# A change to a kernel

A Trainium2 kernel in raw Bass. Each change is traced through the code before it is run; then its result is given, and at the end why.

## The inputs

From the reference program:

~~~python
kernel_name = 'mk_gnn_preln_d2_gnn_r64_388e84'
~~~

The reference program's inputs, by name, type and shape:

~~~text
x: float32 [50000, 256]
src: int32 [12500]
dst: int32 [12500]
edge_attr_64: float32 [12500, 64]
edge_weight: float32 [12500]
L0_gnn_ln_g: float32 [256]
L0_gnn_ln_b: float32 [256]
L0_gnn_Wq: float32 [256, 256]
L0_gnn_bq: float32 [256]
L0_gnn_Wk: float32 [256, 256]
L0_gnn_bk: float32 [256]
L0_gnn_Wv: float32 [256, 256]
L0_gnn_bv: float32 [256]
L0_gnn_Wo: float32 [256, 256]
L0_gnn_bo: float32 [256]
L0_gnn_Wdk: float32 [256, 64]
L0_gnn_bdk: float32 [256]
L0_gnn_Wdv: float32 [256, 64]
L0_gnn_bdv: float32 [256]
L1_gnn_W: float32 [256, 256]
L1_gnn_b: float32 [256]
L1_gnn_W1: float32 [256, 256]
L1_gnn_b1: float32 [256]
L1_gnn_W2: float32 [256, 256]
L1_gnn_b2: float32 [256]
~~~

## The kernel

This version passes the check below. Parts that the changes do not touch are left out, as marked.

~~~python
from contextlib import ExitStack
import concourse.bass as bass
from concourse import mybir
P = 128
D = 256
R = 64
N = 50000
E = 12500
KC = D // P
EC = -(-E // P)
ET = E - (EC - 1) * P
G = 4
# ... lines 13 to 15 left out
COLS = NG * G
SLOTS = -(-2 * E // P) * P
# ... lines 18 to 23 stand in the diff
EPS = 1e-5
PI = 3.14159265358979
# ... lines 26 to 28 left out
I32 = mybir.dt.int32
ALU = mybir.AluOpType
ACT = mybir.ActivationFunctionType
class Step:
    def __init__(self, off, reg=None, unroll=1):
        self.off, self.reg, self.unroll = off, reg, unroll
    def back(self, n):
        return Step(self.off - n, self.reg, self.unroll)
    def within(self, count):
        return self.reg is not None or 0 <= self.off < count
    def past(self, n):
        return self.reg is not None or self.off >= n
    def value(self, add=0, times=1):
        if self.reg is None:
            return (self.off + add) * times
# ... lines 44 to 49 stand in the diff
        return self.reg * (times * (self.unroll // ring)) + times * (self.off // ring + add)
def run_steps(eng, count, depth, unroll, warm, body):
    first = -(-(depth + warm) // unroll)
    last = (count - 1) // unroll
    for s in range(first * unroll):
        body(Step(s))
    with eng.Fori(first, last) as reg:
        for u in range(unroll):
            body(Step(u, reg, unroll))
    for s in range(last * unroll, count + depth):
        body(Step(s))
def build(nc, x, src, dst, edge_attr, edge_weight, ln_g, ln_b, Wq, bq, Wk, bk, Wv, bv, Wo, bo,
          Wdk, bdk, Wdv, bdv, W, b, W1, b1, W2, b2, out):
    ctx = ExitStack()
    with ctx:
        def sb(name, shape, dt=F32):
            return ctx.enter_context(nc.sbuf_tensor(name, shape, dt))
        def ring(name, n, shape, dt=F32):
            return [sb(f"{name}{i}", shape, dt) for i in range(n)]
        def sem(name):
            return ctx.enter_context(nc.semaphore(name))
        def sems(name, n):
            return [sem(f"{name}_{i}") for i in range(n)]
        sums = nc.dram_tensor("sums_dram", (ROWS, 2 * D), F32).ap()
        halves = sums.rearrange("r (h d) -> (r h) d", h=2)
        table = nc.dram_tensor("table_dram", (P * COLS, 2), F32).ap()
        bank = ctx.enter_context(nc.psum_tensor("bank", [P, 8, 512], F32))
        identity = sb("identity", [P, P])
        lower = sb("lower", [P, P])
        upper = sb("upper", [P, P])
        ones = sb("ones", [P, P])
# ... lines 81 to 87 stand in the diff
        early, late = [0], [0]
        def place(taken, shape, dt=F32):
            width = 1
            for n in shape[1:]:
                width *= n
# ... lines 93 to 104 left out
        def temp(shape, dt=F32):
# ... lines 106 to 125 left out
        bias3 = sb("bias3", [3, 4 * D], BF16)
        e_rows = temp([EC, 3, P])
        e_rowf = temp([EC, 2, P])
# ... lines 129 to 140 stand in the diff
        cut = sb("cut", [P, EC])
        ew_part = [temp([P, EC]) for _ in range(3)]
        ew_low = [temp([P, EC], BF16) for _ in range(3)]
        ends_d = sb("ends_d", [P, EC, 2])
        dump_f = sb("dump_f", [P, 1])
        dump2_f = sb("dump2_f", [P, 1])
# ... lines 147 to 161 left out
        s_ld, s_ldw, s_rows = sem("s_ld"), sem("s_ldw"), sem("s_rows")
        s_const, s_dve, s_pre_pe = sem("s_const"), sem("s_dve"), sem("s_pre_pe")
        s_fill, s_table = sem("s_fill"), sem("s_table")
        s_hot, s_hotmm, s_pass = sem("s_hot"), sem("s_hotmm"), sem("s_pass")
        s_fillrow, s_tab_sb, s_cos, s_zero = sem("s_fillrow"), sem("s_tab_sb"), sem("s_cos"), sem("s_zero")
        s_deg, s_rsq = sem("s_deg"), sem("s_rsq")
        s_endsf, s_scan, s_turned, s_ready = sem("s_endsf"), sem("s_scan"), sem("s_turned"), sem("s_ready")
# ... lines 169 to 189 stand in the diff
        KD = ring("kd_", 2, [P, D])
        junk = sb("junk", [P, D])
        junk_e = sb("junk_e", [P, P])
        at = ring("at_", 2, [P, 1])
        sa = ring("sa_", 2, [P, 1])
        aa = ring("aa_", 2, [P, 1])
        EQ = ring("eq_", 2, [P, P])
# ... lines 197 to 217 stand in the diff
        EN = ring("en_", 2, [P, P])
        nr = ring("nr_", 2, [P, 1])
        nr2 = ring("nr2_", 2, [P, 1])
        n_ic, n_row, n_c0, n_tab, n_sc = sem("n_ic"), sems("n_row", 4), sems("n_c0", 2), sems("n_tab", 2), sem("n_sc")
        (n_x1, n_st, n_mv, n_ve, n_rs, n_nb, n_h, n_eq, n_cnt, n_nr, n_nr2, n_en, n_fst, n_dif, n_idx, n_U, n_UB) = [
            sem("n_" + n) for n in "x1 st mv ve rs nb h eq cnt nr nr2 en fst dif idx U UB".split()]
# ... lines 224 to 236 left out
        b_mv = ring("b_mv_", 2, [P, G, 2])
        b_mvh = ring("b_mvh_", 2, [P, G, 2])
        b_ve, b_rs, b_nb = (ring(f"b_{n}_", 2, [P, G, 1]) for n in ("ve", "rs", "nb"))
        b_veh, b_rsh, b_rsd, b_nbh = (ring(f"b_{n}_", 2, [P, G, 1]) for n in ("veh", "rsh", "rsd", "nbh"))
# ... lines 241 to 245 left out
        def pass_on(eng, *waits):
            for s, v in waits:
                eng.wait_ge(s, v)
            if not all(isinstance(v, int) for _, v in waits):
                eng.sem_inc(s_pass)
        block = ctx.enter_context(nc.Block())
        @block.sync
        def _(sp):
            sp.wait_ge(s_zero, 1)
            full = (EC - 1) * P
            for i, t in enumerate((src, dst, edge_weight)):
                to = e_rows[:, i, :] if t.dtype == F32 else e_rows[:, i, :].bitcast(I32)
# ... lines 258 to 278 left out
            to = sums.rearrange("(p k r) d -> p k (r d)", p=P, r=FILL)
# ... lines 280 to 284 left out
            def load_edges(s):
                k = s
                if k.within(EC):
                    n = k.off if k.reg is None else None
                    rows = ET if n == EC - 1 else P
# ... lines 290 to 299 left out
            def load_src(s):
                k = s
                if k.within(EC):
                    n = k.off if k.reg is None else None
                    rows = ET if n == EC - 1 else P
# ... lines 305 to 331 left out
        def _(pool):
            c = [0]
            def link(ins):
                c[0] += 1
                ins.then_inc(s_const, 1)
                pool.wait_ge(s_const, c[0])
# ... lines 338 to 344 left out
            link(pool.iota(edge_no[:, :], [[P, EC]], base=0, channel_multiplier=1))
            link(pool.iota(iota_i[:, :], [[1, COLS]], base=0, channel_multiplier=0))
# ... lines 347 to 353 stand in the diff
            last_entry = pool.to_reg(P * COLS - 1)
# ... lines 355 to 409 stand in the diff
                if k.within(EC):
                    w = [(n_UB, k.value(1)), (n_idx, k.value(1))]
# ... lines 412 to 424 stand in the diff
                    if k.past(2):
                        w += [(n_x1, k.value(-1)), (n_nr, k.value(-1)), (n_dif, k.value(-1))]
                    pass_on(pool, *w)
                    pool.indirect_dma_start(C0[k.slot(2)][:, :], None, halves,
                                            bass.IndirectOffsetOnAxis(ic[k.slot(2)][:, 0:1], 0),
                                            bounds_check=last_half, oob_is_err=True).then_inc(n_c0[k.slot(2)], 16)
                    pool.indirect_dma_start(tab_s[k.slot(2)][:, :], None, table,
                                            bass.IndirectOffsetOnAxis(ic[k.slot(2)][:, 1:2], 0),
                                            bounds_check=last_entry, oob_is_err=True).then_inc(n_tab[k.slot(2)], 16)
            run_steps(pool, EC, 3, 4, 4, messages2)
            pool.wait_ge(n_sc, 16 * EC)
# ... lines 436 to 443 stand in the diff
                                                bass.IndirectOffsetOnAxis(bi[k.slot(2)][:, j:j + 1], 0),
                                                bounds_check=last_row, oob_is_err=True
                                                ).then_inc(g_cg[k.slot(3)], 16)
                if k.within(NG):
                    w = [(g_bi, k.value(1))]
                    if k.past(3):
                        w.append((g_ag, k.value(-2)))
                    pass_on(pool, *w)
# ... lines 452 to 459 stand in the diff
        @block.vector
        def _(dve):
            c = [0]
            def link(ins):
                c[0] += 1
                ins.then_inc(s_dve, 1)
                dve.wait_ge(s_dve, c[0])
            dve.memset(e_rows[:, :, :], 0.0).then_inc(s_zero, 1)
# ... lines 468 to 474 stand in the diff
            link(dve.tensor_copy(dump_f[:, :], dump_i[:, :]))
            link(dve.tensor_scalar(dump2_f[:, :], dump_f[:, :], 1.0, None, ALU.add))
            link(dve.tensor_scalar(valid[:, :], edge_no[:, :], float(E), None, ALU.is_lt))
# ... lines 478 to 485 left out
            dve.tensor_copy(e_rowf[:, :, :], e_rows[:, 0:2, :].bitcast(I32)).then_inc(s_endsf, 1)
# ... lines 487 to 508 left out
            def col(t, k, i=None):
                if i is not None:
                    return t[:, bass.ds(k.value(0), 1), i]
                at0 = t[:, bass.ds(k.value(0), 1)]
                return at0 if len(t.shape) == 2 else at0.rearrange("p a b -> p (a b)")
            def hot(s):
# ... lines 515 to 518 left out
                for i in range(2):
                    dve.tensor_scalar(hot_p[q][:, i, :], iota_p[:, :], col(pkey, k, i), None, ALU.is_equal)
                    last = dve.tensor_scalar(hot_c[q][:, i, :], iota_c[:, :], col(ckey, k, i), None, ALU.is_equal)
                for i in range(3):
                    last = dve.tensor_scalar(hot_p[q][:, 2 + i, :], iota_p[:, :], col(pkey, k, 1), col(ew_part[i], k),
# ... lines 524 to 565 left out
            dve.tensor_copy(wd_t[0:R, :], bank[0:R, 2, :]).then_inc(s_turned, 1)
# ... lines 567 to 576 left out
            for i in (1, 2):
                link(dve.scalar_tensor_tensor(rest3[:, :], piece[i][:, :], pick3[:, i:i + 1], rest3[:, :], ALU.mult,
                                              ALU.add))
            link(dve.tensor_copy(bias3[:, :], rest3[:, :]))
            dve.wait_ge(s_pre_pe, 10)
# ... lines 582 to 599 stand in the diff
                    dve.tensor_tensor(KD[q][:, :], bank[:, 2 + q, 0:D], DS[q][:, 0:D], ALU.mult).then_inc(m_kd, 1)
# ... lines 601 to 677 stand in the diff
                if k.within(EC):
                    w = []
                    if k.past(2):
                        w = [(n_c0[k.slot(2)], k.back(2).turns(2)), (n_tab[k.slot(2)], k.back(2).turns(2))]
                    pass_on(dve, *w)
                    dve.tensor_copy(ic[k.slot(2)][:, 0:1], col(ends_d, k, 0))
                    dve.tensor_copy(ic[k.slot(2)][:, 1:2], col(at_i, k, 1)).then_inc(n_ic, 1)
                a = s.back(1)
                q = a.slot(2)
                if a.within(EC):
# ... lines 688 to 691 left out
                    dve.tensor_tensor(X1e[q][:, :], kept[:, bass.ds(a.value(0), 1), :].rearrange("p a d -> p (a d)"),
                                      C0[q][:, :], ALU.add).then_inc(n_x1, 1)
# ... lines 694 to 697 left out
                    dve.bn_stats(st[q][:, 0, :], X1e[q][:, :]).then_inc(n_st, 1)
                    pass_on(dve, (n_tab[q], a.turns(2)))
# ... lines 700 to 713 stand in the diff
                        dve.wait_ge(n_U, a.value(-1))
                    dve.tensor_scalar(EN[q][:, :], EQ[q][:, :], nr2[q][:, 0:1], None, ALU.mult).then_inc(n_en, 1)
                    dve.wait_ge(n_fst, a.value(1))
# ... lines 717 to 723 stand in the diff
                                             rs[q][:, 0:1, :], ALU.mult, ALU.mult).then_inc(n_nb, 1)
            run_steps(dve, EC, 1, 4, 4, messages2)
# ... lines 726 to 728 left out
            def nodes(s):
                k = s.back(FIN)
                if k.within(NG):
                    if k.past(2):
                        dve.wait_ge(g_out[k.slot(2)], k.back(2).turns(2))
                    dve.wait_ge(g_m2, k.value(1))
                    dve.tensor_tensor(OUT[k.slot(2)], X1[k.slot(6)],
                                      bank[:, 4:6, :].rearrange("p a b -> p (a b)"), ALU.add).then_inc(g_fin, 1)
                k = s
                if k.within(NG):
                    dve.wait_ge(g_x[k.slot(3)], k.turns(3))
# ... lines 740 to 743 left out
                    if k.past(2):
                        w = [(g_cg[k.back(2).slot(3)], k.back(2).turns(3, 16 * G))]
                    pass_on(dve, *w)
                    dve.tensor_copy(bi[k.slot(2)][:, :], slot_i[:, bass.ds(k.value(0, G), G)]).then_inc(g_bi, 1)
                    pass_on(dve, (g_st, k.value(1)))
# ... lines 749 to 754 stand in the diff
                    dve.wait_ge(g_h, r.value(1))
                    dve.tensor_tensor(X1[r.slot(6)], X[r.slot(3)], H[q], ALU.add).then_inc(g_xh, 1)
                if k.within(NG):
                    dve.wait_ge(g_rs, k.value(1))
                    dve.scalar_tensor_tensor(b_nb[k.slot(2)][:, :, :], b_mv[k.slot(2)][:, :, 0:1], -1.0,
                                             b_rs[k.slot(2)][:, :, :], ALU.mult, ALU.mult).then_inc(g_nb, 1)
                if r.within(NG):
                    dve.wait_ge(g_xh, r.value(1))
                    dve.wait_ge(g_cg[r.slot(3)], r.turns(3, 16 * G))
                    dve.tensor_tensor(X1[r.slot(6)].rearrange("p (j d) -> p j d", j=G),
                                      X1[r.slot(6)].rearrange("p (j d) -> p j d", j=G),
                                      CG[r.slot(3)][:, :, 0:D], ALU.add).then_inc(g_x1, 1)
                    dve.wait_ge(g_x1, r.value(1))
                    for j in range(G):
                        ins = dve.bn_stats(b_sth[q][:, j, :], X1[r.slot(6)][:, j * D:(j + 1) * D])
                    ins.then_inc(g_sth, 1)
                    pass_on(dve, (g_sth, r.value(1)))
# ... lines 772 to 777 stand in the diff
                    if k.past(2):
                        dve.wait_ge(g_T, k.value(-1))
                    dve.tensor_tensor(AG[k.slot(2)].rearrange("p (j d) -> p j d", j=G),
                                      H1[k.slot(2)].rearrange("p (j d) -> p j d", j=G),
                                      CG[k.slot(3)][:, :, D:2 * D], ALU.add).then_inc(g_ag, 1)
                if r.within(NG):
                    pass_on(dve, (g_rsh, r.value(1)))
                    dve.tensor_tensor(b_rsd[q][:, :, 0], b_rsh[q][:, :, 0],
                                      dinv2[:, bass.ds(r.value(0, G), G)], ALU.mult).then_inc(g_rsd, 1)
                    dve.wait_ge(g_rsd, r.value(1))
                    dve.scalar_tensor_tensor(b_nbh[q][:, :, :], b_mvh[q][:, :, 0:1], -1.0,
                                             b_rsd[q][:, :, :], ALU.mult, ALU.mult).then_inc(g_nbh, 1)
            run_steps(dve, NG, FIN, 6, 6, nodes)
        @block.scalar
        def _(act):
            act.wait_ge(s_cos, 1)
# ... lines 794 to 807 stand in the diff
                        act.wait_ge(m_sc, k.value(-3, 16))
# ... lines 809 to 843 stand in the diff
                    act.wait_ge(n_U, k.value(1))
                    if k.past(4):
                        act.wait_ge(n_sc, k.value(-3, 16))
                    act.activation(UB[k.slot(4)][:, :], bank[:, k.slot(2), 0:D], ACT.Copy).then_inc(n_UB, 1)
                k = s.back(1)
                if k.within(EC):
# ... lines 850 to 852 left out
                    act.activation(H1e[k.slot(2)][:, :], X1e[k.slot(2)][:, :], ACT.Relu, bias=nb[k.slot(2)][:, 0, :],
                                   scale=rs[k.slot(2)][:, 0, :]).then_inc(n_h, 1)
            run_steps(act, EC, 2, 4, 4, messages2)
            def nodes(s):
# ... lines 857 to 874 left out
                if k.within(NG):
# ... lines 876 to 878 left out
                    for c in range(KC):
                        ins = act.activation(rT[k.slot(2)][:, c * GN:(c + 1) * GN], bank[:, 2 + c, :], ACT.Relu,
                                             bias=b01_col[:, c:c + 1])
                    ins.then_inc(g_rT, 1)
                k = s.back(1)
                if k.within(NG):
# ... lines 885 to 887 left out
                    for j in range(G):
                        ins = act.activation(H1[k.slot(2)][:, j * D:(j + 1) * D], X1[k.slot(6)][:, j * D:(j + 1) * D],
                                             ACT.Relu, bias=b_nbh[k.slot(2)][:, j, :],
                                             scale=b_rsd[k.slot(2)][:, j, :])
# ... lines 892 to 894 left out
        def _(pe):
# ... lines 896 to 902 left out
            def hot(s):
# ... lines 904 to 906 left out
                first, last = k.reg is None and k.off == 0, k.reg is None and k.off == EC - 1
# ... lines 908 to 947 left out
                    ins = pe.matmul(bank[:, 3, m:m + 1], w1_raw[:, k, m * P:(m + 1) * P], b0_col[:, k:k + 1],
                                    start=(k == 0), stop=(k == KC - 1))
# ... lines 950 to 956 stand in the diff
                    if k.past(1):
                        pe.wait_ge(m_zT, k.value(0))
                        pe.wait_ge(m_aT, k.value(0))
                    for i in range(2):
                        for c in range(KC):
# ... lines 962 to 968 stand in the diff
                    if k.past(1):
                        pe.wait_ge(m_ds, k.value(0))
                    pe.matmul(bank[:, 1, :], aT[q][:, :], wd_t[:, :], start=True, stop=True).then_inc(m_D, 1)
                    pe.wait_ge(m_zT, k.value(1))
                    if k.past(2):
                        pe.wait_ge(m_msg, k.value(-1))
# ... lines 975 to 978 left out
                    if k.past(1):
                        pe.wait_ge(m_at, k.value(0))
                    pe.matmul(bank[:, 4, 0:D], ones3[:, :], bias3[:, 0:D], start=True, stop=False)
                    for c in range(KC):
# ... lines 983 to 989 stand in the diff
                    if k.past(1):
                        pe.wait_ge(m_ST, k.value(0))
                    for c in range(KC):
# ... lines 993 to 999 stand in the diff
                        pe.wait_ge(m_UB, k.value(0))
                    for c in range(KC):
# ... lines 1002 to 1008 stand in the diff
                    q = k.slot(2)
# ... lines 1010 to 1015 left out
            def nodes(s):
# ... lines 1017 to 1038 left out
                if k.within(NG):
# ... lines 1040 to 1042 left out
                    for j in range(G):
                        to = bank[:, 4 + j // 2, (j % 2) * D:(j % 2 + 1) * D]
# ... lines 1045 to 1053 left out
def kernel(**inputs):
# ... lines 1055 to 1059 left out
    for name in _INS:
        a = np.ascontiguousarray(inputs[name])
        arrays[f"in_{name}_dram"] = a
        args.append(nc.dram_tensor(f"in_{name}_dram", a.shape, mybir.dt.from_np(a.dtype), kind="ExternalInput").ap())
    args.append(nc.dram_tensor("out_0_dram", (N, D), F32, kind="ExternalOutput").ap())
# ... lines 1065 to 1067 left out
~~~

## The check

Each version is built for the chip and then run in the instruction-level simulator with its race detector on. The run must end, and the outputs must be finite and agree with the reference within bounds. A version can fail by a data race, a semaphore race, a deadlock, NaN or inf, wrong values, a read of memory that it has not written, or a refusal by the build. The simulator fills memory that was never written with NaN and refuses most reads of bytes that still belong to an earlier tile.

## Change 1, to the kernel above

~~~diff
--- before.py
+++ after.py
@@ -18,6 +18,7 @@
 SPARE = 8
 IDLE0 = SLOTS
 DUMP0 = IDLE0 + SPARE * P
+MESSAGE_STEPS = 11
 FILL = 4
 ROWS = -(-(DUMP0 + P) // (FILL * P)) * FILL * P
 CUTOFF = 5.0
@@ -44,6 +45,8 @@
         return self.reg * (self.unroll * times) + (self.off + add) * times
     def slot(self, ring):
         return self.off % ring
+    def pair(self):
+        return self.off // 2 % 2
     def turns(self, ring, times=16, add=1):
         if self.reg is None:
             return times * (self.off // ring + add)
@@ -81,7 +84,6 @@
         ones3 = sb("ones3", [3, P], BF16)
         pick3 = sb("pick3", [3, 3])
         minus_half = sb("minus_half", [P, G])
-        eps_tile = sb("eps_tile", [P, G])
         half_pi = sb("half_pi", [P, 1])
         kept = sb("kept", [P, EC, D])
         room = kept[:, :, :].rearrange("p c d -> p (c d)")
@@ -129,12 +131,12 @@
         src_f = sb("src_f", [P, EC])
         dst_f = sb("dst_f", [P, EC])
         ew_f = sb("ew_f", [P, EC])
-        node_i = sb("node_i", [P, EC, 2], I32)
+        look = sb("look", [P, EC, 4], I32)
+        node_i, at_i = look[:, :, 0:2], look[:, :, 2:4]
         key_i = temp([P, EC, 2], I32)
         key_j = temp([P, EC, 2], I32)
         pkey = temp([P, EC, 2])
         ckey = temp([P, EC, 2])
-        at_i = sb("at_i", [P, EC, 2], I32)
         valid = sb("valid", [P, EC])
         edge_no = temp([P, EC], I32)
         away = temp([P, EC])
@@ -169,21 +171,16 @@
         CG = ring("cg_", 3, [P, G, 2 * D])
         fill_row = CG[0]
         X2 = [CG[1][:, i, :].rearrange("p (a d) -> p a d", a=2) for i in range(4)]
-        H2 = [CG[2][:, i, :].rearrange("p (a d) -> p a d", a=2) for i in range(2)]
-        Z2 = [CG[2][:, 2 + i, :].rearrange("p (a d) -> p a d", a=2) for i in range(2)]
-        ib = ring("ib_", 2, [P, 4], I32)
+        H2 = [CG[2][:, i, :].rearrange("p (a d) -> p a d", a=2) for i in range(4)]
+        Z2 = ring("z2_", 2, [P, 2, D])
+        ib = ring("ib_", 2, [P, 2, 4], I32)
         attr = ring("attr_", 4, [P, R])
         row_d = ring("row_d_", 4, [P, P], I32)
-        st = ring("st_", 2, [P, 2, 6])
-        sth = ring("sth_", 2, [P, 2, 6])
-        mv = ring("mv_", 2, [P, 2, 2])
-        mvh = ring("mvh_", 2, [P, 2, 2])
-        rs = ring("rs_", 2, [P, 2, 1])
-        rsh = ring("rsh_", 2, [P, 2, 1])
-        ve = ring("ve_", 2, [P, 2, 1])
-        veh = ring("veh_", 2, [P, 2, 1])
-        nb = ring("nb_", 2, [P, 2, 1])
-        nbh = ring("nbh_", 2, [P, 2, 1])
+        st = ring("st_", 2, [P, 4, 6])
+        mv = ring("mv_", 2, [P, 4, 2])
+        ve = ring("ve_", 2, [P, 4, 1])
+        rs = ring("rs_", 2, [P, 4, 1])
+        nb = ring("nb_", 2, [P, 4, 1])
         zT = ring("zT_", 2, [P, 2 * KC, P])
         aT = ring("aT_", 2, [R + 1, P])
         DS = ring("ds_", 2, [P, 2 * D])
@@ -197,21 +194,22 @@
         MSG = ring("msg_", 2, [P, D])
         ST = ring("stt_", 2, [P, KC, P])
         UB = ring("ub_", 4, [P, D])
-        tab_d = ring("tab_d_", 2, [P, 2])
-        cnt = ring("cnt_", 2, [P, 1])
-        fst = ring("fst_", 2, [P, 1])
-        dif = ring("dif_", 2, [P, 1])
-        sidx = ring("sidx_", 4, [P, 1], I32)
+        tab_d = ring("tab_d_", 2, [P, 2, 2])
+        cnt = ring("cnt_", 2, [P, 2])
+        dif = ring("dif_", 2, [P, 2])
+        fst = ring("fst_", 2, [P, 2])
+        sidx = ring("sidx_", 2, [P, 2], I32)
         m_ib, m_row, m_attr = sem("m_ib"), sems("m_row", 4), sems("m_attr", 4)
         m_x, m_tab = sems("m_x", 4), sems("m_tab", 2)
-        (m_st, m_mv, m_ve, m_rs, m_nb, m_h, m_sth, m_mvh, m_veh, m_rsh, m_nbh, m_z, m_xh, m_T, m_zT, m_aT, m_D,
-         m_qkv, m_ds, m_kd, m_at, m_sa, m_aa, m_eq, m_cnt, m_fst, m_dif, m_idx, m_msg, m_S, m_ST, m_U, m_UB, m_keep) = [
-            sem("m_" + n) for n in ("st mv ve rs nb h sth mvh veh rsh nbh z xh T zT aT D qkv ds kd at sa aa eq cnt fst "
-                                    "dif idx msg S ST U UB keep").split()]
+        (m_st, m_mv, m_ve, m_rs, m_nb, m_h, m_z, m_xh, m_T, m_zT, m_aT, m_D, m_qkv, m_ds, m_kd, m_at, m_sa, m_aa,
+         m_eq, m_cnt, m_dif, m_fst, m_idx, m_msg, m_S, m_ST, m_U, m_UB, m_keep) = [
+            sem("m_" + n) for n in ("st mv ve rs nb h z xh T zT aT D qkv ds kd at sa aa eq cnt dif fst idx msg S ST U "
+                                    "UB keep").split()]
         m_sc = sem("m_sc")
         C0 = ring("c0_", 2, [P, D])
         X1e = ring("x1e_", 2, [P, D])
         H1e = ring("h1e_", 2, [P, D])
+        sidx2 = ring("sidx2_", 4, [P, 1], I32)
         ic = ring("ic_", 2, [P, 2], I32)
         row_s = ring("row_s_", 4, [P, P], I32)
         tab_s = ring("tab_s_", 2, [P, 2])
@@ -347,7 +345,6 @@
             link(pool.iota(idle_i[:, :], [[0, COLS // SPARE], [1, SPARE]], base=IDLE0, channel_multiplier=SPARE))
             link(pool.iota(dump_i[:, :], [[0, 1]], base=2 * DUMP0, channel_multiplier=2))
             link(pool.memset(minus_half[:, :], -0.5))
-            link(pool.memset(eps_tile[:, :], EPS))
             last_node = pool.to_reg(N - 1)
             last_half = pool.to_reg(2 * ROWS - 1)
             last_row = pool.to_reg(ROWS - 1)
@@ -355,55 +352,48 @@
             pool.wait_ge(s_deg, 1)
             pool.tensor_tensor(deg1[:, :], deg1[:, :],
                                minus_half[:, 0:1].broadcast_to([P, COLS]), ALU.pow).then_inc(s_rsq, 1)
-            def inv_sqrt(var, tmp, to, width, ready, mid, done, k):
+            def inv_sqrt(var, to, ready, done, k):
+                width = var.shape[1]
                 pool.wait_ge(ready, k.value(1))
-                pool.tensor_tensor(tmp, var, eps_tile[:, 0:width].rearrange("p (a b) -> p a b", b=1),
-                                   ALU.add).then_inc(mid, 1)
-                pool.wait_ge(mid, k.value(1))
-                pool.tensor_tensor(to, tmp, minus_half[:, 0:width].rearrange("p (a b) -> p a b", b=1),
+                pool.tensor_tensor(to, var, minus_half[:, 0:width].rearrange("p (a b) -> p a b", b=1),
                                    ALU.pow).then_inc(done, 1)
-            SC = 7
+            def scatter_add(idx, rows, done):
+                pool.indirect_dma_start(halves, bass.IndirectOffsetOnAxis(idx, 0), rows, None,
+                                        bounds_check=last_half, compute_op=ALU.add).then_inc(done, 16)
+            def gather(to, table, idx, bound, done):
+                pool.indirect_dma_start(to, None, table, bass.IndirectOffsetOnAxis(idx, 0), bounds_check=bound,
+                                        oob_is_err=True).then_inc(done, 16)
             def messages(s):
-                k = s.back(SC)
-                if k.within(EC):
-                    w = [(m_UB, k.value(1)), (m_idx, k.value(1))]
+                k = s
+                pair, half = k.pair(), k.slot(2)
+                if k.within(EC):
+                    w = []
+                    if half == 0:
+                        w.append((m_ib, k.turns(2, 1)))
+                        if k.past(4):
+                            w.append((m_keep, k.turns(2, 1, -1)))
+                    if k.past(4):
+                        w.append((m_xh, k.value(-3)))
+                    pass_on(pool, *w)
+                    for i in range(2):
+                        gather(X2[k.slot(4)][:, i, :], x, ib[pair][:, half, i:i + 1], last_node, m_x[k.slot(4)])
+                u = s.back(1)
+                if u.within(EC + 2):
+                    inv_sqrt(ve[u.slot(2)][:, :, :], rs[u.slot(2)][:, :, :], m_ve, m_rs, u)
+                if k.within(EC):
+                    if not k.past(1):
+                        pool.wait_ge(s_table, 16)
+                    gather(tab_d[pair][:, half, :], table, ib[pair][:, half, 2:3], last_entry, m_tab[pair])
+                k = s.back(11)
+                if k.within(EC):
+                    w = [(m_UB, k.value(1)), (m_idx, k.turns(2, 1))]
                     if k.past(1):
                         w.append((m_sc, k.value(0, 16)))
                     else:
                         w.append((s_fill, 16 * (ROWS // (FILL * P))))
                     pass_on(pool, *w)
-                    pool.indirect_dma_start(halves, bass.IndirectOffsetOnAxis(sidx[k.slot(4)][:, :], 0),
-                                            UB[k.slot(4)][:, :], None, bounds_check=last_half,
-                                            compute_op=ALU.add).then_inc(m_sc, 16)
-                k = s.back(1)
-                if k.within(EC):
-                    inv_sqrt(mv[k.slot(2)][:, :, 1:2], ve[k.slot(2)][:, :, :], rs[k.slot(2)][:, :, :], 2,
-                             m_mv, m_ve, m_rs, k)
-                k = s
-                if k.within(EC):
-                    w = [(m_ib, k.value(1))]
-                    if k.past(4):
-                        w.append((m_xh, k.value(-3)))
-                        w.append((m_h, k.value(-3)))
-                    pass_on(pool, *w)
-                    for i in range(2):
-                        pool.indirect_dma_start(X2[k.slot(4)][:, i, :], None, x,
-                                                bass.IndirectOffsetOnAxis(ib[k.slot(2)][:, i:i + 1], 0),
-                                                bounds_check=last_node, oob_is_err=True
-                                                ).then_inc(m_x[k.slot(4)], 16)
-                    if not k.past(1):
-                        pool.wait_ge(s_table, 16)
-                    if k.past(2):
-                        pass_on(pool, (m_keep, k.value(-1)))
-                    pool.indirect_dma_start(tab_d[k.slot(2)][:, :], None, table,
-                                            bass.IndirectOffsetOnAxis(ib[k.slot(2)][:, 2:3], 0),
-                                            bounds_check=last_entry, oob_is_err=True
-                                            ).then_inc(m_tab[k.slot(2)], 16)
-                k = s.back(2)
-                if k.within(EC):
-                    inv_sqrt(mvh[k.slot(2)][:, :, 1:2], veh[k.slot(2)][:, :, :], rsh[k.slot(2)][:, :, :], 2,
-                             m_mvh, m_veh, m_rsh, k)
-            run_steps(pool, EC, SC, 4, 4, messages)
+                    scatter_add(sidx[k.pair()][:, k.slot(2):k.slot(2) + 1], UB[k.slot(4)][:, :], m_sc)
+            run_steps(pool, EC, MESSAGE_STEPS, 4, 4, messages)
             pool.wait_ge(m_sc, 16 * EC)
             def messages2(s):
                 k = s.back(3)
@@ -412,13 +402,12 @@
                     if k.past(1):
                         w.append((n_sc, k.value(0, 16)))
                     pass_on(pool, *w)
-                    pool.indirect_dma_start(halves, bass.IndirectOffsetOnAxis(sidx[k.slot(4)][:, :], 0),
+                    pool.indirect_dma_start(halves, bass.IndirectOffsetOnAxis(sidx2[k.slot(4)][:, :], 0),
                                             UB[k.slot(4)][:, :], None, bounds_check=last_half,
                                             compute_op=ALU.add).then_inc(n_sc, 16)
                 k = s.back(1)
                 if k.within(EC):
-                    inv_sqrt(mv[k.slot(2)][:, 0:1, 1:2], ve[k.slot(2)][:, 0:1, :], rs[k.slot(2)][:, 0:1, :], 1,
-                             n_mv, n_ve, n_rs, k)
+                    inv_sqrt(ve[k.slot(2)][:, 0:1, :], rs[k.slot(2)][:, 0:1, :], n_ve, n_rs, k)
                 k = s
                 if k.within(EC):
                     w = [(n_ic, k.value(1))]
@@ -436,8 +425,7 @@
             def nodes(s):
                 k = s
                 if k.within(NG):
-                    inv_sqrt(b_mv[k.slot(2)][:, :, 1:2], b_ve[k.slot(2)][:, :, :], b_rs[k.slot(2)][:, :, :], G,
-                             g_mv, g_ve, g_rs, k)
+                    inv_sqrt(b_ve[k.slot(2)][:, :, :], b_rs[k.slot(2)][:, :, :], g_ve, g_rs, k)
                 def gathers(js):
                     for j in js:
                         pool.indirect_dma_start(CG[k.slot(3)][:, j, :], None, sums,
@@ -452,8 +440,7 @@
                     gathers(range(0, 2))
                 k1 = s.back(1)
                 if k1.within(NG):
-                    inv_sqrt(b_mvh[k1.slot(2)][:, :, 1:2], b_veh[k1.slot(2)][:, :, :], b_rsh[k1.slot(2)][:, :, :], G,
-                             g_mvh, g_veh, g_rsh, k1)
+                    inv_sqrt(b_veh[k1.slot(2)][:, :, :], b_rsh[k1.slot(2)][:, :, :], g_veh, g_rsh, k1)
                 if k.within(NG):
                     gathers(range(2, G))
             run_steps(pool, NG, 1, 6, 3, nodes)
@@ -468,7 +455,7 @@
             dve.memset(fill_row[:, :, :], 0.0).then_inc(s_zero, 1)
             link(dve.memset(half_pi[:, :], PI / 2))
             link(dve.memset(ones3[:, :], 1.0))
-            dve.wait_ge(s_const, 10)
+            dve.wait_ge(s_const, 9)
             link(dve.tensor_copy(iota_c[:, :], iota_i[:, :]))
             link(dve.tensor_copy(iota_p[:, :], iota_i[:, 0:P]))
             link(dve.tensor_copy(idle_f[:, :], idle_i[:, :]))
@@ -582,18 +569,20 @@
             link(dve.tensor_copy(w01[:, :, :].rearrange("p k d -> p (k d)"), bank[:, 6, :]))
             dve.tensor_tensor(b01_col[:, :], b1_col[:, :], bank[:, 3, 0:KC], ALU.add).then_inc(s_ready, 1)
             dve.wait_ge(s_table, 16)
+            for i in range(2):
+                link(dve.memset(mv[i][:, 2:4, :], 0.0))
+            def pair_of(t, k, *i):
+                return t[(slice(None), bass.ds(k.value(0), 2), *i)]
+            def indices(k):
+                dve.tensor_copy(ib[k.pair()][:, :, :], pair_of(look, k, slice(None))).then_inc(m_ib, 1)
+            indices(Step(0))
             def messages(s):
-                k = s
-                if k.within(EC):
-                    w = []
-                    if k.past(2):
-                        w = [(m_x[k.back(2).slot(4)], k.back(2).turns(4, 32)),
-                             (m_tab[k.slot(2)], k.back(2).turns(2))]
-                    pass_on(dve, *w)
-                    dve.tensor_copy(ib[k.slot(2)][:, 0:2], col(node_i, k))
-                    dve.tensor_copy(ib[k.slot(2)][:, 2:4], col(at_i, k)).then_inc(m_ib, 1)
-                m, a, h, t = s.back(5), s.back(1), s.back(2), s.back(6)
-                q = m.slot(2)
+                a, h, t, m, f = s.back(1), s.back(3), s.back(5), s.back(7), s.back(9)
+                u, q, v = s.back(1), m.slot(2), s.back(2)
+                if v.within(EC + 2):
+                    dve.wait_ge(m_rs, v.value(1))
+                    dve.scalar_tensor_tensor(nb[v.slot(2)][:, :, :], mv[v.slot(2)][:, :, 0:1], -1.0,
+                                             rs[v.slot(2)][:, :, :], ALU.mult, ALU.mult).then_inc(m_nb, 1)
                 if m.within(EC):
                     dve.wait_ge(m_qkv, m.value(1))
                     dve.wait_ge(m_ds, m.value(1))
@@ -601,77 +590,73 @@
                 if a.within(EC):
                     dve.wait_ge(m_x[a.slot(4)], a.turns(4, 32))
                     for i in range(2):
-                        ins = dve.bn_stats(st[a.slot(2)][:, i, :], X2[a.slot(4)][:, i, :])
-                    ins.then_inc(m_st, 1)
+                        ins = dve.bn_stats(st[u.slot(2)][:, i, :], X2[a.slot(4)][:, i, :])
                 if m.within(EC):
                     dve.wait_ge(m_kd, m.value(1))
                     dve.tensor_tensor_reduce(junk[:, :], bank[:, 4, 0:D], KD[q][:, :], 1.0, 0.0,
                                              ALU.mult, ALU.add, at[q][:, :]).then_inc(m_at, 1)
-                if a.within(EC):
-                    pass_on(dve, (m_st, a.value(1)))
+                if h.within(EC):
+                    dve.wait_ge(m_h, h.value(1))
                     for i in range(2):
-                        ins = dve.bn_aggr(mv[a.slot(2)][:, i, :], st[a.slot(2)][:, i, :])
-                    ins.then_inc(m_mv, 1)
+                        ins = dve.bn_stats(st[u.slot(2)][:, 2 + i, :], H2[h.slot(4)][:, i, :])
+                if u.within(EC + 2):
+                    ins.then_inc(m_st, 1)
                 if m.within(EC):
-                    pass_on(dve, (m_row[m.slot(4)], m.turns(4)))
+                    dve.wait_ge(m_row[m.slot(4)], m.turns(4))
+                    if m.past(2):
+                        dve.wait_ge(m_S, m.value(-1))
                     dve.tensor_scalar(EQ[q][:, :], row_d[m.slot(4)][:, :], col(dst_f, m), None,
                                       ALU.is_equal).then_inc(m_eq, 1)
-                if t.within(EC):
-                    dve.wait_ge(m_S, t.value(1))
-                    dve.tensor_copy(ST[t.slot(2)][:, :, :].rearrange("p k e -> p (k e)"),
+                if u.within(EC + 2):
+                    pass_on(dve, (m_st, u.value(1)))
+                    for i in [0, 1] * a.within(EC) + [2, 3] * h.within(EC):
+                        ins = dve.bn_aggr(mv[u.slot(2)][:, i, :], st[u.slot(2)][:, i, :])
+                    ins.then_inc(m_mv, 1)
+                if f.within(EC):
+                    dve.wait_ge(m_S, f.value(1))
+                    dve.tensor_copy(ST[f.slot(2)][:, :, :].rearrange("p k e -> p (k e)"),
                                     bank[:, 5, 0:KC * P]).then_inc(m_ST, 1)
+                if u.within(EC + 2):
+                    dve.wait_ge(m_mv, u.value(1))
+                    dve.tensor_scalar(ve[u.slot(2)][:, :, :], mv[u.slot(2)][:, :, 1:2], EPS, None,
+                                      ALU.add).then_inc(m_ve, 1)
                 if m.within(EC):
                     dve.wait_ge(m_sa, m.value(1))
                     dve.tensor_scalar(aa[q][:, :], sa[q][:, :], col(cut, m), None, ALU.mult).then_inc(m_aa, 1)
-                if a.within(EC):
-                    dve.wait_ge(m_rs, a.value(1))
-                    dve.scalar_tensor_tensor(nb[a.slot(2)][:, :, :], mv[a.slot(2)][:, :, 0:1], -1.0,
-                                             rs[a.slot(2)][:, :, :], ALU.mult, ALU.mult).then_inc(m_nb, 1)
-                if m.within(EC):
                     dve.wait_ge(m_eq, m.value(1))
                     dve.tensor_tensor_reduce(junk_e[:, :], EQ[q][:, :], lower[:, :], 1.0, 0.0, ALU.mult, ALU.add,
-                                             cnt[q][:, :]).then_inc(m_cnt, 1)
+                                             cnt[m.pair()][:, q:q + 1]).then_inc(m_cnt, 1)
                     dve.wait_ge(m_aa, m.value(1))
                     dve.scalar_tensor_tensor(MSG[q][:, :], bank[:, 2 + q, D:2 * D], aa[q][:, 0:1], DS[q][:, D:2 * D],
                                              ALU.mult, ALU.mult).then_inc(m_msg, 1)
+                last = f.within(EC) and f.slot(2) == 1
+                z, first = f.pair(), f.back(1)
+                if last:
+                    dve.tensor_scalar(dif[z][:, :], pair_of(ends_d, first, 0), dump_f[:, 0:1], None,
+                                      ALU.subtract).then_inc(m_dif, 1)
                 if h.within(EC):
-                    dve.wait_ge(m_h, h.value(1))
-                    for i in range(2):
-                        ins = dve.bn_stats(sth[h.slot(2)][:, i, :], H2[h.slot(2)][:, i, :])
-                    ins.then_inc(m_sth, 1)
                     dve.tensor_tensor(kept[:, bass.ds(h.value(0), 1), :].rearrange("p a d -> p (a d)"),
-                                      X2[h.slot(4)][:, 0, :], H2[h.slot(2)][:, 0, :], ALU.add).then_inc(m_xh, 1)
-                    pass_on(dve, (m_sth, h.value(1)))
-                    for i in range(2):
-                        ins = dve.bn_aggr(mvh[h.slot(2)][:, i, :], sth[h.slot(2)][:, i, :])
-                    ins.then_inc(m_mvh, 1)
-                if a.within(EC):
-                    pass_on(dve, (m_tab[a.slot(2)], a.turns(2)))
-                    dve.tensor_copy(col(ends_d, a), tab_d[a.slot(2)][:, :]).then_inc(m_keep, 1)
-                if m.within(EC):
-                    pass_on(dve, (m_cnt, m.value(1)), (m_keep, m.value(1)))
-                    dve.tensor_scalar(fst[q][:, :], cnt[q][:, :], 0.5, col(valid, m), ALU.is_lt,
-                                      ALU.mult)
-                    dve.tensor_tensor(dif[q][:, :], col(ends_d, m, 0), dump_f[:, :], ALU.subtract).then_inc(m_fst, 1)
-                w3 = s.back(3)
-                if w3.within(EC):
-                    dve.wait_ge(m_T, w3.value(1))
-                    if w3.past(2):
-                        dve.wait_ge(m_D, w3.value(-1))
-                    dve.tensor_copy(aT[w3.slot(2)][0:R, :], bank[0:R, 7, 0:P]).then_inc(m_aT, 1)
-                if m.within(EC):
-                    w = [(m_fst, m.value(1))]
-                    if m.past(4):
-                        w.append((m_sc, m.value(-3, 16)))
-                    for z, v in w:
-                        dve.wait_ge(z, v)
-                    dve.scalar_tensor_tensor(sidx[m.slot(4)][:, :], dif[q][:, :], fst[q][:, 0:1], dump_f[:, :],
-                                             ALU.mult, ALU.add).then_inc(m_idx, 1)
-                if h.within(EC):
-                    dve.wait_ge(m_rsh, h.value(1))
-                    dve.scalar_tensor_tensor(nbh[h.slot(2)][:, :, :], mvh[h.slot(2)][:, :, 0:1], -1.0,
-                                             rsh[h.slot(2)][:, :, :], ALU.mult, ALU.mult).then_inc(m_nbh, 1)
-            run_steps(dve, EC, 6, 4, 4, messages)
+                                      X2[h.slot(4)][:, 0, :], H2[h.slot(4)][:, 0, :], ALU.add).then_inc(m_xh, 1)
+                if last:
+                    dve.wait_ge(m_dif, f.turns(2, 1))
+                    dve.scalar_tensor_tensor(fst[z][:, :], cnt[z][:, :], 0.5, dif[z][:, :], ALU.is_lt,
+                                             ALU.mult).then_inc(m_fst, 1)
+                if t.within(EC):
+                    dve.wait_ge(m_T, t.value(1))
+                    dve.tensor_copy(aT[t.slot(2)][0:R, :], bank[0:R, 7, 0:P]).then_inc(m_aT, 1)
+                if last:
+                    dve.wait_ge(m_fst, f.turns(2, 1))
+                    if f.past(4):
+                        dve.wait_ge(m_sc, f.value(-3, 16))
+                    dve.tensor_scalar(sidx[z][:, :], fst[z][:, :], dump_f[:, 0:1], None, ALU.add).then_inc(m_idx, 1)
+                if a.within(EC) and a.slot(2) == 1:
+                    pass_on(dve, (m_tab[a.pair()], a.turns(4, 32)))
+                    dve.tensor_copy(pair_of(ends_d, a.back(1), slice(None)), tab_d[a.pair()][:, :, :]
+                                    ).then_inc(m_keep, 1)
+                n = s.back(-1)
+                if n.within(EC) and n.slot(2) == 0:
+                    indices(n)
+            run_steps(dve, EC, MESSAGE_STEPS, 4, 4, messages)
             dve.wait_ge(m_xh, EC)
             def messages2(s):
                 k = s
@@ -700,14 +685,16 @@
                     dve.tensor_tensor(nr[q][:, :], tab_s[q][:, 1:2], col(ew_f, a), ALU.mult).then_inc(n_nr, 1)
                     pass_on(dve, (n_st, a.value(1)))
                     dve.bn_aggr(mv[q][:, 0, :], st[q][:, 0, :]).then_inc(n_mv, 1)
+                    dve.wait_ge(n_mv, a.value(1))
+                    dve.tensor_scalar(ve[q][:, 0:1, :], mv[q][:, 0:1, 1:2], EPS, None, ALU.add).then_inc(n_ve, 1)
                     dve.wait_ge(n_eq, a.value(1))
                     dve.tensor_tensor_reduce(junk_e[:, :], EQ[q][:, :], lower[:, :], 1.0, 0.0, ALU.mult, ALU.add,
-                                             cnt[q][:, :]).then_inc(n_cnt, 1)
+                                             cnt[q][:, 0:1]).then_inc(n_cnt, 1)
                     pass_on(dve, (n_nr, a.value(1)))
                     dve.tensor_tensor(nr2[q][:, :], nr[q][:, :], col(ends_d, a, 1), ALU.mult).then_inc(n_nr2, 1)
-                    dve.tensor_tensor(dif[q][:, :], tab_s[q][:, 0:1], dump_f[:, :], ALU.subtract).then_inc(n_dif, 1)
+                    dve.tensor_tensor(dif[q][:, 0:1], tab_s[q][:, 0:1], dump_f[:, :], ALU.subtract).then_inc(n_dif, 1)
                     pass_on(dve, (n_cnt, a.value(1)))
-                    dve.tensor_scalar(fst[q][:, :], cnt[q][:, :], 0.5, col(valid, a), ALU.is_lt,
+                    dve.tensor_scalar(fst[q][:, 0:1], cnt[q][:, 0:1], 0.5, col(valid, a), ALU.is_lt,
                                       ALU.mult).then_inc(n_fst, 1)
                     dve.wait_ge(n_nr2, a.value(1))
                     if a.past(2):
@@ -717,7 +704,7 @@
                     dve.wait_ge(n_dif, a.value(1))
                     if a.past(4):
                         dve.wait_ge(n_sc, a.value(-3, 16))
-                    dve.scalar_tensor_tensor(sidx[a.slot(4)][:, :], dif[q][:, :], fst[q][:, 0:1], dump2_f[:, :],
+                    dve.scalar_tensor_tensor(sidx2[a.slot(4)][:, :], dif[q][:, 0:1], fst[q][:, 0:1], dump2_f[:, :],
                                              ALU.mult, ALU.add).then_inc(n_idx, 1)
                     dve.wait_ge(n_rs, a.value(1))
                     dve.scalar_tensor_tensor(nb[q][:, 0:1, :], mv[q][:, 0:1, 0:1], -1.0,
@@ -749,6 +736,9 @@
                     for j in range(G):
                         ins = dve.bn_aggr(b_mv[k.slot(2)][:, j, :], b_st[k.slot(2)][:, j, :])
                     ins.then_inc(g_mv, 1)
+                    dve.wait_ge(g_mv, k.value(1))
+                    dve.tensor_scalar(b_ve[k.slot(2)][:, :, :], b_mv[k.slot(2)][:, :, 1:2], EPS, None,
+                                      ALU.add).then_inc(g_ve, 1)
                 r = s.back(1)
                 q = r.slot(2)
                 if r.within(NG):
@@ -772,6 +762,8 @@
                     for j in range(G):
                         ins = dve.bn_aggr(b_mvh[q][:, j, :], b_sth[q][:, j, :])
                     ins.then_inc(g_mvh, 1)
+                    dve.wait_ge(g_mvh, r.value(1))
+                    dve.tensor_scalar(b_veh[q][:, :, :], b_mvh[q][:, :, 1:2], EPS, None, ALU.add).then_inc(g_veh, 1)
                 k = s.back(2)
                 if k.within(NG):
                     dve.wait_ge(g_h1, k.value(1))
@@ -794,14 +786,7 @@
             act.wait_ge(s_dve, 1)
             act.activation(cut[:, :], cut[:, :], ACT.Sin, bias=half_pi[:, 0:1], scale=-1.0).then_inc(s_cos, 1)
             def messages(s):
-                k = s.back(3)
-                if k.within(EC):
-                    act.wait_ge(m_T, k.value(1))
-                    if k.past(2):
-                        act.wait_ge(m_qkv, k.value(-1))
-                    act.activation(zT[k.slot(2)][:, :, :].rearrange("p a e -> p (a e)"), bank[:, 0, :],
-                                   ACT.Copy).then_inc(m_zT, 1)
-                k = s.back(7)
+                k = s.back(10)
                 if k.within(EC):
                     act.wait_ge(m_U, k.value(1))
                     if k.past(4):
@@ -809,35 +794,42 @@
                     act.activation(UB[k.slot(4)][:, :], bank[:, 6, 0:D], ACT.Copy).then_inc(m_UB, 1)
                 k = s.back(5)
                 if k.within(EC):
+                    act.wait_ge(m_T, k.value(1))
+                    if k.past(2):
+                        act.wait_ge(m_qkv, k.value(-1))
+                    act.activation(zT[k.slot(2)][:, :, :].rearrange("p a e -> p (a e)"), bank[:, 0, :],
+                                   ACT.Copy).then_inc(m_zT, 1)
+                k = s.back(2)
+                if k.within(EC):
+                    act.wait_ge(m_nb, k.value(1))
+                    if k.past(4):
+                        act.wait_ge(m_xh, k.value(-3))
+                    for i in range(2):
+                        ins = act.activation(H2[k.slot(4)][:, i, :], X2[k.slot(4)][:, i, :], ACT.Relu,
+                                             bias=nb[k.slot(2)][:, i, :], scale=rs[k.slot(2)][:, i, :])
+                    ins.then_inc(m_h, 1)
+                k = s.back(7)
+                if k.within(EC):
                     act.wait_ge(m_at, k.value(1))
                     if k.past(2):
                         act.wait_ge(m_aa, k.value(-1))
                     act.activation(sa[k.slot(2)][:, :], at[k.slot(2)][:, :], ACT.Silu).then_inc(m_sa, 1)
                 k = s.back(4)
                 if k.within(EC):
+                    act.wait_ge(m_nb, k.value(3))
+                    if k.past(2):
+                        act.wait_ge(m_T, k.value(-1))
+                    for i in range(2):
+                        ins = act.activation(Z2[k.slot(2)][:, i, :], H2[k.slot(4)][:, i, :], ACT.Identity,
+                                             bias=nb[k.slot(2)][:, 2 + i, :], scale=rs[k.slot(2)][:, 2 + i, :])
+                    ins.then_inc(m_z, 1)
+                k = s.back(6)
+                if k.within(EC):
                     act.wait_ge(m_D, k.value(1))
                     if k.past(2):
                         act.wait_ge(m_msg, k.value(-1))
                     act.activation(DS[k.slot(2)][:, :], bank[:, 1, :], ACT.Silu).then_inc(m_ds, 1)
-                k = s.back(1)
-                if k.within(EC):
-                    act.wait_ge(m_nb, k.value(1))
-                    if k.past(2):
-                        act.wait_ge(m_xh, k.value(-1))
-                    for i in range(2):
-                        ins = act.activation(H2[k.slot(2)][:, i, :], X2[k.slot(4)][:, i, :], ACT.Relu,
-                                             bias=nb[k.slot(2)][:, i, :], scale=rs[k.slot(2)][:, i, :])
-                    ins.then_inc(m_h, 1)
-                k = s.back(2)
-                if k.within(EC):
-                    act.wait_ge(m_nbh, k.value(1))
-                    if k.past(2):
-                        act.wait_ge(m_T, k.value(-1))
-                    for i in range(2):
-                        ins = act.activation(Z2[k.slot(2)][:, i, :], H2[k.slot(2)][:, i, :], ACT.Identity,
-                                             bias=nbh[k.slot(2)][:, i, :], scale=rsh[k.slot(2)][:, i, :])
-                    ins.then_inc(m_z, 1)
-            run_steps(act, EC, 7, 4, 4, messages)
+            run_steps(act, EC, MESSAGE_STEPS, 4, 4, messages)
             def messages2(s):
                 k = s.back(2)
                 if k.within(EC):
@@ -950,7 +942,7 @@
             ins.then_inc(s_pre_pe, 1)
             pe.wait_ge(s_ready, 1)
             def messages(s):
-                k = s.back(3)
+                k = s.back(5)
                 if k.within(EC):
                     pe.wait_ge(m_z, k.value(1))
                     pe.wait_ge(m_attr[k.slot(4)], k.turns(4))
@@ -962,7 +954,7 @@
                             pe.transpose(bank[:, 0, (i * KC + c) * P:(i * KC + c + 1) * P],
                                          Z2[k.slot(2)][:, i, c * P:(c + 1) * P], identity[:, :])
                     pe.transpose(bank[0:R, 7, 0:P], attr[k.slot(4)][:, :], identity[:, :]).then_inc(m_T, 1)
-                k = s.back(4)
+                k = s.back(6)
                 if k.within(EC):
                     q = k.slot(2)
                     pe.wait_ge(m_aT, k.value(1))
@@ -983,7 +975,7 @@
                         ins = pe.matmul(bank[:, 4, 0:D], zT[q][:, c, :], qkv_w[:, c, 0:D], start=False,
                                         stop=(c == KC - 1))
                     ins.then_inc(m_qkv, 1)
-                k = s.back(5)
+                k = s.back(8)
                 if k.within(EC):
                     pe.wait_ge(m_msg, k.value(1))
                     pe.wait_ge(m_eq, k.value(1))
@@ -993,7 +985,7 @@
                         ins = pe.matmul(bank[:, 5, c * P:(c + 1) * P], MSG[k.slot(2)][:, c * P:(c + 1) * P],
                                         EQ[k.slot(2)][:, :], start=True, stop=True)
                     ins.then_inc(m_S, 1)
-                k = s.back(6)
+                k = s.back(9)
                 if k.within(EC):
                     pe.wait_ge(m_ST, k.value(1))
                     if k.past(1):
@@ -1002,7 +994,7 @@
                         ins = pe.matmul(bank[:, 6, 0:D], ST[k.slot(2)][:, c, :], wo_t[:, c, :], start=(c == 0),
                                         stop=(c == KC - 1))
                     ins.then_inc(m_U, 1)
-            run_steps(pe, EC, 6, 4, 4, messages)
+            run_steps(pe, EC, MESSAGE_STEPS, 4, 4, messages)
             def messages2(s):
                 k = s.back(1)
                 if k.within(EC):
~~~

### Trace

1. The hunks, in order.
- `MESSAGE_STEPS = 11`; `pair()` gives off//2 % 2.
- `eps_tile` removed; `look` holds `node_i` and `at_i` as views.
- `H2` becomes four rows of `CG[2]`; `Z2` gets its own ring of 2; `ib`, `tab_d`, `cnt`, `dif`, `fst`, `sidx` become pairwise; `st/mv/ve/rs/nb` widen to 4 rows, and the `...h` rings and semaphores go.
- `sidx2` added for messages2.
- Pool: the eps memset goes; `inv_sqrt` only does the pow; messages reordered.
- DVE: s_const 10 becomes 9; messages rewritten; EPS added on DVE in all three phases.
- ACT and PE: stages at new distances.

2. Trips. EC = 98 (last rows 84), 49 pairs. `first` = ceil(15/4) = 4, `last` = 97//4 = 24, so steps 0..15 are unrolled, 16..95 are in the Fori, 96..108 unrolled. Inside the Fori `within` is true, and the deepest stage is 16-11 = 5, the furthest ahead is 95+1 = 96, so all are legal. `pair` and `slot` with negative offsets have period 4, equal to the unroll. Closed.

3. s_const: one linked memset left before the DVE reads, so 10 becomes 9. Consistent with the old total.

4. `ib`. `indices(Step(0))` gives m_ib 1, and step 1 writes pair 1 (n = 2), giving 2. Pool at k = 0, 2 waits `k.turns(2, 1)` = 1, 2. At step 3, n = 4 rewrites `ib[0]`; DVE has by then waited m_x for a = 0, 1, 2 and m_tab[0] at a = 1, so the gathers that read `ib[0]` are done. At step 97, n = 98 is out of range. Closed.

5. `tab_d`. Two gathers per pair add 32; the wait `a.turns(4, 32)` at a = 1 is 32, at a = 5 is 64, the full count each time. The Pool rewrite at k = 4 waits m_keep 1. Closed.

6. `sidx`, `cnt`. At f = 5 the wait `m_sc, f.value(-3, 16)` = 32 covers scatters 0 and 1, which used pair 0. The scatter waits `k.turns(2, 1)`. Is `cnt` visible to `fst` with no m_cnt wait? `MSG(f)` follows `cnt(f)` on DVE, PE waits m_msg, and DVE waits `m_S, f.value(1)` before `fst`. Ordered. EQ's rewrite has the added `m_S, m.value(-1)` wait, covering S(m-2).

7. Statistics group u holds X2 rows 0:2 for edge tile u and H2 rows 2:4 for tile u-2. For u = 0, 1 rows 2:4 of `mv` are the zero memset, linked; so ve = 1e-5 and the pow is finite. For u = 98, 99 rows 0:2 are stale but finite. `ins` is always bound, since a or h is within range. m_st, m_mv, m_ve, m_rs, m_nb each count to 100. ACT's `m_nb, k.value(3)` in Z2(k) asks for group k+2, the same slot as k. Right values.

8. Deadlock? DVE step s needs H2(s-3) (ACT step s-1), S(s-9) and qkv(s-7) (PE step s-1), sa(s-7) (ACT step s, whose H2(s-2) needs nb from the head of DVE step s and whose sa needs `at` from earlier in it). Pool's rs(s-1) needs ve(s-1) from DVE step s, whose gather a = s-1 was issued in the Pool step before. ACT's zT(s-5) needs PE T(s-5), which needs Z2(s-5) from ACT step s-1. No cycle.

9. Reuse of `nb` and `rs`, ring 2. Pool's `inv_sqrt` writes all four rows of `rs[u.slot(2)]`; its only new wait is `ready` = m_ve. The ACT readers of group w-2 in that slot are H2(w-2) (rows 0:2) and Z2(w-4) (rows 2:4). Does m_ve >= w+1 imply that both finished?
 H2(w-2): DVE waits `m_h, h.value(1)` with h = w-2 before ve(w). Closed.
 Z2(w-4): ACT's order within a step is UB, zT, H2(s-2), sa(s-7), Z2(s-4), DS(s-6). H2(w-2) and Z2(w-4) are both in ACT step w, and H2 comes first. So m_h says nothing about Z2(w-4).

10. Other orderings for that pair. DVE at step w+1 has `dve.wait_ge(m_ds, m.value(1))`, m = w-6, ahead of ve(w). DS(w-6) is in ACT step w, after Z2(w-4); the Trainium skill's PSUM page gives ScalarE's queue as strict FIFO, so this covers Z2(w-4). But only when m = w-6 >= 0, that is w >= 6.

11. First trips, w = 4 (slot 0). DVE step 5: v = 3 waits m_rs 4; m = -2, so no m_ds, m_qkv or m_sa wait; a = 4 waits m_x; h = 2 waits m_h 3; then aggr(4) and ve(4), raising m_ve to 5. The wait that would help, t = 0 with `m_T` >= 1 (PE has read Z2(0)), stands later in the same step, after ve(4). In step 4, t = -1, so nothing there.
 Pool step 5: k = 5 waits m_xh 2 (half 1, no m_ib or m_keep), then m_ve 5, then writes `rs[0]`. Step 4's waits were m_ib 3, m_keep 1, m_xh 1, m_ve 4; none comes from Z2.
 ACT step 4: H2(2) increments m_h to 3; then Z2(0) reads `scale=rs[k.slot(2)][:, 2 + i, :]`, slot 0. After m_h 3 there are two independent chains: ACT runs Z2(0), while DVE then Pool reach the write of `rs[0]`. m_z is waited on by PE only. No chain joins them.
 w = 5 is the same: DVE step 6 has m = -1, and its earlier t wait covers Z2(0) only, so Z2(1) and rs(5) on `rs[1]` are unordered.

12. Does `nb` share the fault? nb(4) is written at DVE step 6, after step 5's `m_T` >= 1, which follows Z2(0). nb(5) follows m_T >= 2 at step 6. Closed. The old code kept `rsh` safe: group k+2 waited H2(k+2) in ACT step k+3, after Z2(k) in step k+2.

13. Remaining places. X2's gather dropped m_h, but m_xh follows DVE's wait on m_h. H2(k+4) on ACT waits m_xh k+1 and m_nb k+5, and nb(k+4) follows DVE's `m_T` >= k+1, which follows Z2(k). Z2(k) rewrites after m_T k-1. messages2 and nodes wait m_mv-style counts before adding EPS, and Pool waits the new ve counts. The new DVE operands are SBUF fp32 or I32, legal. Space growth is small: Z2 adds 4 KiB, and the removed rings and eps give a little back; the total cannot be formed.

14. Weighing. The one fault is Pool's write of `rs` for groups 4 and 5 against ACT's Z2(0) and Z2(1) reads. On a typical schedule Z2 would finish first, since DVE still has six or more instructions to run, so values would probably be right; but no semaphore orders the accesses, and a detector that goes by order reports it in the first steps. The forecast is a data race on `rs`; the remaining doubt is whether the detector flags a pair that only timing separates.

Verdict before the run: it fails with a data race (chance of passing: 24 in 100).

### Result

The version failed with a data race.

~~~text
RaceCondition: Single-core race (core 0)
WRITE(rs_0) without proper synchronization with prior op READ(rs_0) which is Activation instruction #8, but this WRITE is only synchronized with Activation instructions through #7.
Prior Instruction I-4168 : ACT Activation wait:S[m_nb]>=3 out=[dt.float32@z2_0_set:[[512, 128], [1, 256]]] in=[dt.float32@cg_2_set:[[2048, 128], [1, 256]], dt.float32@nb_0_set+2:[[4, 128], [1, 1]], dt.float32@rs_0_set+2:[[4, 128], [1, 1]], 0] func=ActivationFunctionType.Identity 
Current Instruction I-532 :  PL TensorTensor wait:S[m_ve]>=5 out=[dt.float32@rs_0_set:[[4, 128], [1, 4]]] in=[dt.float32@ve_0_set:[[4, 128], [1, 4]], dt.float32@minus_half_set:[[4, 128], [1, 4]]] op=AluOpType.pow  update:S[m_rs]++1
~~~

## Trying a fix

Steps 9 to 11 of the trace found this. The WRITE is Pool's `pow` of group 4 on `rs_0`, with `m_ve` >= 5 its wait. The READ, Activation #8 with `m_nb` >= 3, is the last half of Z2(0); H2(2), covered by `m_h`, ends at #7. The missing wait is on `m_z`.

~~~diff
--- before.py
+++ after.py
@@ -380,4 +380,6 @@
                 u = s.back(1)
                 if u.within(EC + 2):
+                    if u.past(4):
+                        pool.wait_ge(m_z, u.value(-3))
                     inv_sqrt(ve[u.slot(2)][:, :, :], rs[u.slot(2)][:, :, :], m_ve, m_rs, u)
                 if k.within(EC):
~~~

Group u now waits for `m_z` >= u-3, so Z2(u-4) has finished before `rs` is rewritten; group 4 waits for 1, group 99 for 96. The new `nb` follows through `m_rs`. Z2(u-4) needs only nb(u-2) and other work due before Pool's step u+1, so no cycle forms. Later `m_z` increments follow the counted ones on the same queue. A second hidden fault remains the main risk. Chance of passing: 82 in 100.

The patched version stopped with an error in the simulator.

~~~text
ValueError: indirect scatter repeats destination indices within one instruction (index: positions) {0: [84, 85, 86, 87, 88, 89, 90, 91, 92, 93, 94, 95, 96, 97, 98, 99, 100, 101, 102, 103, 104, 105, 106, 107, 108, 109, 110, 111, 112, 113, 114, 115, 116, 117, 118, 119, 120, 121, 122, 123, 124, 125, 126, 127]} with compute_op=add: trn2 combines the initial value with ONE of those positions' data, not all of them; destination indices must be unique within an indirect DMA
~~~

### A second try, on top of the first

The first fault is gone: no race on `rs` is reported, and the run stops at another one that it hid. Positions 84 to 127 are the 44 rows past ET = 84 in edge tile 97, and all give index 0 to the adding scatter. The old `fst` was (`cnt` < 0.5) times `col(valid, m)`, so a row without an edge got 0 and `sidx` became its own `dump_f`. The change makes `fst` (`cnt` < 0.5) times `dif` and drops `valid`. There `cnt` is likely 0 and `ends_d` likely 0, both resting on left-out lines, so `dif` = -`dump_f` and `sidx` = 0. A repair can bring `valid` back for each pair. The write of `dif` has room for it in the same instruction, with its counts unchanged. The printed `messages2` still multiplies by `valid`.

~~~diff
--- before.py
+++ after.py
@@ -635,6 +635,6 @@
                 z, first = f.pair(), f.back(1)
                 if last:
-                    dve.tensor_scalar(dif[z][:, :], pair_of(ends_d, first, 0), dump_f[:, 0:1], None,
-                                      ALU.subtract).then_inc(m_dif, 1)
+                    dve.scalar_tensor_tensor(dif[z][:, :], pair_of(ends_d, first, 0), dump_f[:, 0:1],
+                                             pair_of(valid, first), ALU.subtract, ALU.mult).then_inc(m_dif, 1)
                 if h.within(EC):
                     dve.tensor_tensor(kept[:, bass.ds(h.value(0), 1), :].rearrange("p a d -> p (a d)"),
~~~

For tile 97 `valid` is 0 from partition 84 on, so `dif` and `fst` are 0 and `sidx` is `dump_f`, whose values step by 2 and differ on every partition. Valid rows keep their values, and every semaphore count stays. Both inputs are [P, 2] in SBUF fp32. The risks are a fault in a later phase that this stop hid, or a refusal of the three-operand form. Chance of passing: 86 in 100.

The patched version passed the check.

The patched version passed, and it was not run on a chip. Both hunks cure: the `m_z` wait orders Z2(u-4) before the pow, and `valid` again gives padding rows their own index. Given up is Pool's freedom to run ahead of Z2. The second try called the padding rows' `cnt` and `ends_d` only likely, but the refusal bears them out: without `valid`, `sidx` is `ends_d` where `cnt` < 0.5 and `dump_f` elsewhere. `dump_f` is never 0, so index 0 means that `cnt` was below 0.5 and `ends_d` gave 0. One wording is false: "the last half of Z2(0)". Operands `rs_0_set+2` and `nb_0_set+2` are row 2, i = 0, so it is the first half.

## Why change 1 failed

A rewrite must be ordered after every earlier read of the same bytes; where the reader is on another engine, a semaphore chain must give that order. The race detector's message applies that rule, and the Trainium skill's overview page calls unsynced concurrent access to the same memory a real hazard. Before the change the separate `rsh` was rewritten only after H2(k+2), in a later ACT step than Z2(k), so the strict FIFO of ScalarE's queue gave the chain. On a chip nothing would keep Z2(0) from being scaled with group 4's values (not run).

The second fault has its own rule: with `compute_op=ALU.add`, the in-bounds destination indices must be unique within one indirect DMA. The Trainium skill's DMA page says that with accumulate-add a repeated row ends with the initial value plus exactly one addend, never the sum. Before the change the factor `col(valid, m)` in `fst` sent each padding row to its own dump row.

The trace in hindsight. Steps 9 to 11 decided the race: ACT's order of H2 before Z2, the `m_ds` wait absent until w >= 6, and the pair Z2(0) against rs(4). That settles step 14's doubt whether the detector flags a pair that timing alone separates. The companion pair, Z2(1) against rs(5), is not named in the message; the code leaves it open in the same way, and the `m_z` wait covers it too.

Steps 3 and 13 rested partly on left-out lines, for the s_const total and the space.

Step 14 says too much with "The one fault", and its "values would probably be right" overlooks the repeated scatter indices. Step 6 checks the waits around `cnt`, `fst` and `sidx` but not the values: the factor `col(valid, m)` is gone from `fst`, and the trace never lists that. The run after the first try shows that this loss fails the check by itself once the race is closed.

To carry over. When separate statistics rings are merged into one tile that a single instruction rewrites, list every reader of every row and find the wait that puts the rewrite after each of them, directly or through the queue order of the reader's engine ahead of the counted increment, on the first trips too, where waits guarded by `within` of deeper stages are absent. When an expression is rewritten, account for each factor of the old one, and try the new one on the padding rows of the last tile.
